# A change to a kernel

A Trainium2 kernel in raw Bass. Each change is traced through the code before it is run; then its result is given, and at the end why.

## The inputs

From the reference program:

~~~python
kernel_name = 'mk_seq_postln_d1_jaxref_r8_af33ec'
_drawn_inputs = setup_inputs
def setup_inputs(seed: int=0):
    np.random.seed(seed)
    _w = jnp.asarray
    def _L0_attn_setup():
        import jax, jax.numpy as jnp
        import numpy as np
        B, S, D = (4, 512, 128)
        key = jax.random.key(seed)
        ks = jax.random.split(key, 7)
        scale = 1.0 / np.sqrt(D)
        return {'x': jax.random.normal(ks[0], (B, S, D), dtype=jnp.float32), 'W_in': jax.random.normal(ks[1], (D, D), dtype=jnp.float32) * scale, 'W_select': jax.random.normal(ks[2], (D, D), dtype=jnp.float32) * scale, 'W_gate': jax.random.normal(ks[3], (D, D), dtype=jnp.float32) * scale, 'W_out': jax.random.normal(ks[4], (D, D), dtype=jnp.float32) * scale, 'W_delta': jax.random.normal(ks[5], (D, D), dtype=jnp.float32) * scale, 'log_a': jax.random.normal(ks[6], (D,), dtype=jnp.float32) * 0.1}
    _L0_attn_in = _L0_attn_setup()
    def _L0_ffn_setup():
        import jax, jax.numpy as jnp
        import numpy as np
        TOPK = 8
        BN_EPS = 1e-05
        key = jax.random.key(seed)
        ks = jax.random.split(key, 5)
        b, n, d = (2, 128, 128)
        h, nk, kd = (8, 32, 128)
        ne = nk * nk
        scale = 0.02
        return {'inputs': jax.random.normal(ks[0], (b, n, d), jnp.float32), 'gamma': jnp.ones((d,), jnp.float32), 'beta': jnp.zeros((d,), jnp.float32), 'w_q': jax.random.normal(ks[1], (2 * h * kd, d), jnp.float32) * scale, 'keys': jax.random.normal(ks[2], (h, nk, 2, kd), jnp.float32) * scale, 'key_in': jax.random.normal(ks[3], (ne, d), jnp.float32) * scale, 'key_out': jax.random.normal(ks[4], (ne, d), jnp.float32) * scale}
    _L0_ffn_in = _L0_ffn_setup()
    _d = {'L0_attn_x': _L0_attn_in['x'], 'L0_attn_W_in': _L0_attn_in['W_in'], 'L0_attn_W_select': _L0_attn_in['W_select'], 'L0_attn_W_gate': _L0_attn_in['W_gate'], 'L0_attn_W_out': _L0_attn_in['W_out'], 'L0_attn_W_delta': _L0_attn_in['W_delta'], 'L0_attn_log_a': _L0_attn_in['log_a'], 'L0_ffn_gamma': _L0_ffn_in['gamma'], 'L0_ffn_beta': _L0_ffn_in['beta'], 'L0_ffn_w_q': _L0_ffn_in['w_q'], 'L0_ffn_keys': _L0_ffn_in['keys'], 'L0_ffn_key_in': _L0_ffn_in['key_in'], 'L0_ffn_key_out': _L0_ffn_in['key_out']}
    _x0 = _d['L0_attn_x']
    _d['L0_attn_x'] = jax.random.normal(jax.random.fold_in(jax.random.key(seed), 1), (4, 1024, 128), dtype=_x0.dtype)
    del _x0
    return _d
def setup_inputs(seed=0):
    import zlib
    import numpy as np
    out = dict(_drawn_inputs(seed))
    spreads = {'L0_ffn_gamma': (1.0, 0.6), 'L0_ffn_beta': (0.0, 0.8)}
    factors = {'L0_attn_log_a': 7.388,
     'L0_ffn_w_q': 8.0,
     'L0_ffn_keys': 8.0,
     'L0_ffn_key_in': 8.0,
     'L0_ffn_key_out': 8.0}
    for name, (base, spread) in spreads.items():
        noise = np.random.default_rng([zlib.crc32(name.encode()), seed]).standard_normal(out[name].shape)
        drawn = base * np.exp(spread * noise) if base else spread * noise
        out[name] = jnp.asarray(drawn.astype(out[name].dtype))
    for name, factor in factors.items():
        out[name] = (out[name] * factor).astype(out[name].dtype)
    return out
~~~

## The kernel

This version passes the check below. Parts that the changes do not touch are left out, as marked.

~~~python
from contextlib import ExitStack
import concourse.bass as bass
from concourse import mybir
ALU = mybir.AluOpType
ACT = mybir.ActivationFunctionType
AX_X = mybir.AxisListType.X
F32 = mybir.dt.float32
F16 = mybir.dt.float16
U16 = mybir.dt.uint16
U32 = mybir.dt.uint32
I32 = mybir.dt.int32
P = 128
LN_EPS = 1e-5
BN_EPS = 1e-5
W_SCALE = 2.0 ** 14
REPLACED = -3.0e38
CODE_BASE = 128
def seqffn_kernel(nc, x, w_in, w_select, w_gate, w_out, w_delta, log_a, gamma, beta, w_q, keys,
                  key_in, key_out, out):
    B, S, D = x.shape
    H, NK, _, KD = keys.shape
    NE = NK * NK
    TOPK = 8
    T = B * S // P
    CH = 4
    CW = CH * P
    NCH = T // CH
    HALVES = S // CW
    ROWS = 2 * H
    NCAND = 20
    SL = H * TOPK
    JL, JH = 4, NK // 4
    assert D == P and KD == P and NK == 32 and H == 8 and NE == JH * P
    x_v = x.rearrange("b (n p) d -> p (b n) d", p=P)
    out_v = out.rearrange("b (n p) d -> p (b n) d", p=P)
    with ExitStack() as ctx:
        def sb(name, shape, dt=F32):
            return ctx.enter_context(nc.sbuf_tensor(name, shape, dt))
        def sem(name):
            return ctx.enter_context(nc.semaphore(name))
        psum = ctx.enter_context(nc.psum_tensor("psum", [P, 8 * 512], F32))
        def bank(i):
            return psum[:, i * 512:(i + 1) * 512]
        ident = sb("ident", [P, P])
        ident16 = sb("ident16", [P, P], F16)
        iota_i = sb("iota_i", [P, 2, NK, 2], I32)
        iota = sb("iota", [P, 2, NK, 2], F16)
# ... lines 48 to 52 left out
        trn = sb("trn", [P, 17, P])
        wq = sb("wq", [P, ROWS, P])
        ko = sb("ko", [P, JH, P])
        msim = sb("msim", [P, ROWS * NK])
        xs = sb("xs", [P, 2, CH, P])
        shared = sb("shared", [P, 9, 2, CW])
        xT, absd, lnd, sp, decay, tin, sel, gate, states = (shared[:, i] for i in range(9))
        st1 = sb("st1", [P, T, 6])
# ... lines 61 to 90 stand in the diff
        hotw = sb("hotw", [P, 2, 2, P // 2, NK, 2], F16)
        pev = shared[:, 0:4].rearrange("p a b w -> p (a b w)").rearrange("p (j t) -> p j t", j=NK)
        pt = sb("pt", [P, JH, CW])
        gl = shared[:, 4:8].rearrange("p a b w -> p (a b) w")
        zf = sb("zf", [P, CH, P])
        st2 = sb("st2", [P, CH, 6])
        mv2 = sb("mv2", [P, CH, 2])
        rstd2 = sb("rstd2", [P, CH])
        outb = sb("outb", [P, CH, P])
        words16 = words[:, :, :, :].rearrange("p w h c -> p w (h c)").bitcast(U16).rearrange(
            "p w (c s) -> p w c s", s=2)
        picked16 = picked[:, :, :, :].rearrange("p w h k -> p w (h k)").bitcast(U16).rearrange(
            "p w (k s) -> p w k s", s=2)
        ex16 = ex[:, :].bitcast(U16).rearrange("p (c s) -> p s c", s=2)
        exk16 = exk[:, :, :].rearrange("p h k -> p (h k)").bitcast(U16).rearrange(
# ... lines 106 to 112 stand in the diff
            xT_mm xT_evac z_delta z_in z_sel z_gate ln_done sp_raw sp_done decay_done tin_done
            sel_done gate_done upd_done scan_done gated y1_mm x1_sum st1_done mv1_done sd1 rstd1_done
            nrm x1T_mm x1T_evac bst_done x1_copy bmv_done bsd_done bsd_inv bsc_half bsc_mu bsc_done
            xn_done sim_mm sims_ready vals_done idx_done ixf_done cand_done top_done dif_done ex_done
            lo_done code_done marked_done hi_done picked_done exk_done codes_done z_done zinv_done
            wk_done whi_done wlo_done conv_done lists_mm lists_evac hoty_done hot_done hotlo_done
            p_mm p_evac relaid g_mm gelu_done a_done y2_mm zf_done st2_done mv2_done sd2 rstd2_done
            out_done stored""".split()
        s = {n: sem(n) for n in names}
        block = ctx.enter_context(nc.Block())
        def wait(eng, name, value):
            if isinstance(value, int) and value <= 0:
                return
            eng.wait_ge(s[name], value)
        def hold(eng, name, value):
            wait(eng, name, value)
            if not isinstance(value, int):
                eng.sem_inc(s["passed"], 1)
        @block.sync
        def _(sp_eng):
            for n, w in enumerate((w_delta, w_in, w_select, w_gate, w_out)):
                sp_eng.dma_start(nat[:, n, :], w).then_inc(s["ld_w"], 16)
            def batch_row(b):
                for k in range(HALVES):
                    wait(sp_eng, "x1_sum", b * 2)
                    wait(sp_eng, "xT_mm", b * 2)
                    sp_eng.dma_start(xs[:, k, :, :], x_v[:, bass.ds(b * (2 * CH) + k * CH, CH), :]).then_inc(
                        s[f"ld_x{k}"], 16)
            batch_row(0)
            with sp_eng.Fori(1, B) as b:
                batch_row(b)
            def relayout(q):
                hold(sp_eng, "p_evac", q * 4 + 4)
                wait(sp_eng, "a_done", q * JH)
                for c in range(4):
                    for jl in range(JL):
                        sp_eng.dma_start(pt[32 * jl:32 * jl + 32, :, c * P:(c + 1) * P],
                                         pev[32 * c:32 * c + 32, jl * JH:(jl + 1) * JH, :]).then_inc(s["relaid"], 16)
            def store(q):
# ... lines 152 to 162 stand in the diff
        def _(pool):
# ... lines 164 to 170 stand in the diff
                                   pattern=[[-1, P]], channel_multiplier=1).then_inc(s["c_ident"], 1)
            pool.iota(iota_i[:, 0], pattern=[[NK, NK], [0, 2]], base=0, channel_multiplier=0)
            pool.iota(iota_i[:, 1], pattern=[[1, NK], [0, 2]], base=0, channel_multiplier=0).then_inc(s["c_iota"], 1)
            def chunk_pair(b):
                for k in range(2):
                    wait(pool, "nrm", b * 2 + (k + 1))
                    pool.tensor_copy(x1[:, bass.ds(b * (2 * CH) + k * CH, CH), :], xs[:, k, :, :]).then_inc(s["x1_copy"], 1)
# ... lines 178 to 197 stand in the diff
            act.dma_start(cols[:, 1:2], gamma.rearrange("(d o) -> d o", o=1)).then_inc(s["ld_rest"], 16)
            act.dma_start(cols[:, 2:3], beta.rearrange("(d o) -> d o", o=1)).then_inc(s["ld_rest"], 16)
            for g in range(2):
                act.dma_start(nat[:, 5 + 2 * g:7 + 2 * g, :],
                              keys[4 * g:4 * g + 4].rearrange("h k p d -> (h k) p d")).then_inc(s["ld_keys"], 16)
            for jl in range(JL):
                for dst, src in ((nat[32 * jl:32 * jl + 32, 9:17, :], key_in), (ko[32 * jl:32 * jl + 32, :, :], key_out)):
                    act.dma_start(dst, src.rearrange("(i l h) d -> l i h d", l=JL, h=JH)[jl]).then_inc(s["ld_keys"], 16)
            act.dma_start(wq[:, :, :], w_q.rearrange("(r k) d -> k r d", k=P)).then_inc(s["ld_keys"], 16)
            def weights_out(g):
                n = min(4, 17 - 4 * g)
                act.wait_ge(s["w_trn"], g + 1)
                act.activation(trn[:, 4 * g:4 * g + n, :], b_w[g % 2][:, 0:n * P], ACT.Copy).then_inc(s["w_evac"], 1)
# ... lines 211 to 217 left out
            def batch_row(b):
                for k in range(2):
# ... lines 220 to 223 left out
                    act.activation(sp[:, k], absd[:, k], ACT.Exp, scale=-1.0).then_inc(s["decay_done"], 1)
                    wait(act, "decay_done", b * 8 + (3 * k + 2))
                    act.activation(lnd[:, k], sp[:, k], ACT.Ln, bias=1.0).then_inc(s["decay_done"], 1)
                    wait(act, "decay_done", b * 8 + (3 * k + 3))
                    act.nop().then_inc(s["ln_done"], 1)
                for k in range(2):
                    wait(act, "sp_done", b * 2 + (k + 1))
                    wait(act, "scan_done", b * 2)
                    act.activation(decay[:, k], sp[:, k], ACT.Exp, scale=neg_a[:, 0:1]).then_inc(s["decay_done"], 1)
# ... lines 233 to 241 left out
            with act.Fori(1, B) as b:
# ... lines 243 to 246 left out
            act.activation(msim[:, :], b_w[1], ACT.Copy).then_inc(s["m_evac"], 1)
            act.wait_ge(s["mv1_done"], 6)
            act.wait_ge(s["c_misc"], 1)
            act.activation(rstd1[:, :], mv1[:, :, 1], ACT.Sqrt, bias=eps[:, 0:1]).then_inc(s["sd1"], 1)
            def chunk_pair(b):
                for k in range(2):
                    wait(act, "x1T_mm", b * 2 + (k + 1))
                    act.activation(x1T[:, bass.ds(b * (2 * CW) + k * CW, CW)], b_in if k else b_delta,
                                   ACT.Copy).then_inc(s["x1T_evac"], 1)
            chunk_pair(0)
            with act.Fori(1, NCH // 2) as b:
                chunk_pair(b)
            act.wait_ge(s["bmv_done"], 1)
# ... lines 260 to 332 stand in the diff
        def _(dve):
            dve.wait_ge(s["c_iota"], 1)
            dve.tensor_copy(iota[:, :, :, :], iota_i[:, :, :, :]).then_inc(s["iota_done"], 1)
            def batch_row(b):
# ... lines 337 to 340 left out
                for k in range(2):
                    wait(dve, "ln_done", b * 2 + (k + 1))
                    dve.scalar_tensor_tensor(out=absd[:, k], in0=b_delta, scalar=0.0, in1=lnd[:, k],
                                             op0=ALU.max, op1=ALU.add).then_inc(s["sp_raw"], 1)
                    wait(dve, "sp_raw", b * 2 + (k + 1))
                    dve.tensor_scalar(sp[:, k], absd[:, k], 1e-4, None, ALU.max).then_inc(s["sp_done"], 1)
                for k in range(2):
                    wait(dve, "tin_done", b * 2 + (k + 1))
                    wait(dve, "sel_done", b * 2 + (k + 1))
                    dve.tensor_tensor(tin[:, k], tin[:, k], sel[:, k], ALU.mult).then_inc(s["upd_done"], 1)
                    wait(dve, "upd_done", b * 2 + (k + 1))
                    wait(dve, "decay_done", b * 8 + (7 + k))
                    dve.tensor_tensor_scan(states[:, k], decay[:, k], tin[:, k],
                                           0.0 if k == 0 else states[:, 0, CW - 1:CW],
                                           ALU.mult, ALU.add).then_inc(s["scan_done"], 1)
# ... lines 356 to 358 left out
                    dve.tensor_tensor(sel[:, k], states[:, k], gate[:, k], ALU.mult).then_inc(s["gated"], 1)
                for k in range(2):
                    wait(dve, "y1_mm", b * 2 + (k + 1))
                    at = b * (2 * CH) + k * CH
                    dve.tensor_tensor(x1[:, bass.ds(at, CH), :], b_y1.rearrange("p (t d) -> p t d", t=CH), xs[:, k],
                                      ALU.add).then_inc(s["x1_sum"], 1)
                    wait(dve, "x1_sum", b * 2 + (k + 1))
                    for t in range(CH):
                        dve.bn_stats(st1[:, bass.ds(at + t, 1), :], x1[:, bass.ds(at + t, 1), :]).then_inc(s["st1_done"], 1)
            batch_row(0)
            with dve.Fori(1, B) as b:
                batch_row(b)
            dve.wait_ge(s["st1_done"], T)
            dve.tensor_tensor(mv1[:, :, 0], st1[:, :, 1], st1[:, :, 4], ALU.add).then_inc(s["mv1_done"], 1)
            dve.tensor_tensor(mv1[:, :, 1], st1[:, :, 1], st1[:, :, 4], ALU.subtract).then_inc(s["mv1_done"], 1)
            dve.tensor_tensor(rstd1[:, :], st1[:, :, 2], st1[:, :, 5], ALU.add).then_inc(s["mv1_done"], 1)
            dve.wait_ge(s["mv1_done"], 3)
            dve.tensor_scalar(mv1[:, :, 0], mv1[:, :, 0], 0.5, None, ALU.mult).then_inc(s["mv1_done"], 1)
            dve.scalar_tensor_tensor(out=mv1[:, :, 1], in0=mv1[:, :, 1], scalar=0.25, in1=mv1[:, :, 1],
                                     op0=ALU.mult, op1=ALU.mult).then_inc(s["mv1_done"], 1)
            dve.wait_ge(s["mv1_done"], 5)
            dve.scalar_tensor_tensor(out=mv1[:, :, 1], in0=rstd1[:, :], scalar=1.0 / D, in1=mv1[:, :, 1],
                                     op0=ALU.mult, op1=ALU.add).then_inc(s["mv1_done"], 1)
# ... lines 382 to 384 left out
            def chunk_pair(b):
                for k in range(2):
                    wait(dve, "x1T_mm", b * 2)
                    wait(dve, "x1_copy", b * 2)
                    for t in range(CH):
                        n = b * (2 * CH) + (k * CH + t)
                        last = dve.tensor_scalar(xs[:, k, t:t + 1, :], x1[:, bass.ds(n, 1), :], mv1[:, bass.ds(n, 1), 0],
                                                 rstd1[:, bass.ds(n, 1)], ALU.subtract, ALU.mult)
                    last.then_inc(s["nrm"], 1)
                for k in range(2):
                    wait(dve, "x1T_evac", b * 2 + (k + 1))
                    dve.bn_stats(bst[:, bass.ds(b * 2 + k, 1), :], b_in if k else b_delta).then_inc(s["bst_done"], 1)
            chunk_pair(0)
            with dve.Fori(1, NCH // 2) as b:
                chunk_pair(b)
            dve.wait_ge(s["bst_done"], NCH)
            dve.bn_aggr(bmv[:, :], bst[:, :, :]).then_inc(s["bmv_done"], 1)
            dve.wait_ge(s["bsd_done"], 1)
            dve.reciprocal(bsd[:, :], bsd[:, :]).then_inc(s["bsd_inv"], 1)
            dve.wait_ge(s["bsd_inv"], 1)
            dve.tensor_tensor(bsc[:, 0:1], bsd[:, :], cols[:, 1:2], ALU.mult).then_inc(s["bsc_half"], 1)
            dve.wait_ge(s["bsc_half"], 1)
# ... lines 407 to 454 stand in the diff
                        in0=marked[:, :, :].rearrange("p h c -> p (h c)"), scalar=REPLACED / 2,
# ... lines 456 to 512 stand in the diff
                wait(dve, "zf_done", q + 1)
                for t in range(CH):
                    last = dve.bn_stats(st2[:, t, :], zf[:, t, :])
                last.then_inc(s["st2_done"], 1)
                hold(dve, "st2_done", q + 1)
                for t in range(CH):
                    last = dve.bn_aggr(mv2[:, t, :], st2[:, t, :])
                last.then_inc(s["mv2_done"], 1)
            def norm_out(q):
                wait(dve, "sd2", q + 1)
                dve.reciprocal(rstd2[:, :], rstd2[:, :]).then_inc(s["rstd2_done"], 1)
                wait(dve, "rstd2_done", q + 1)
                wait(dve, "stored", q * 16)
                for t in range(CH):
# ... lines 527 to 555 stand in the diff
        def _(pe):
            def weights(g):
                if g >= 2:
                    pe.wait_ge(s["w_evac"], g - 1)
                for n in range(4 * g, min(4 * g + 4, 17)):
                    last = pe.transpose(b_w[g % 2][:, (n % 4) * P:(n % 4 + 1) * P], nat[:, n, :], ident[:, :])
                last.then_inc(s["w_trn"], 1)
# ... lines 563 to 568 left out
            def batch_row(b):
                for k in range(2):
                    wait(pe, f"ld_x{k}", b * 16 + 16)
                    wait(pe, "xT_evac", b * 2 + k)
                    for t in range(CH):
                        last = pe.transpose(b_xT[:, t * P:(t + 1) * P], xs[:, k, t, :], ident[:, :])
                    last.then_inc(s["xT_mm"], 1)
                    wait(pe, "xT_evac", b * 2 + (k + 1))
                    for n, (to, done, used) in enumerate(((b_delta, "z_delta", "sp_raw"), (b_in, "z_in", "tin_done"),
                                                          (b_sel, "z_sel", "sel_done"), (b_gate, "z_gate", "gate_done"))):
                        wait(pe, used, b * 2 + k)
                        pe.matmul(to, trn[:, n, :], xT[:, k], start=True, stop=True).then_inc(s[done], 1)
                for k in range(2):
                    wait(pe, "gated", b * 2 + (k + 1))
                    wait(pe, "x1_sum", b * 2 + k)
                    for t in range(CH):
                        last = pe.matmul(b_y1[:, t * P:(t + 1) * P], sel[:, k, t * P:(t + 1) * P], trn[:, 4, :],
                                         start=True, stop=True)
                    last.then_inc(s["y1_mm"], 1)
            batch_row(0)
            with pe.Fori(1, B) as b:
# ... lines 590 to 593 left out
            for r in range(ROWS):
                p, h = r // H, r % H
                last = pe.matmul(b_w[1][:, r * NK:(r + 1) * NK], wq[:, r, :],
                                 trn[:, 5 + 2 * (h // 4) + p, (h % 4) * NK:(h % 4 + 1) * NK], start=True, stop=True)
            last.then_inc(s["m_mm"], 1)
            def chunk_pair(b):
                for k in range(2):
# ... lines 601 to 604 left out
                    for t in range(CH):
                        last = pe.transpose(to[:, t * P:(t + 1) * P], xs[:, k, t, :], ident[:, :])
                    last.then_inc(s["x1T_mm"], 1)
            chunk_pair(0)
            with pe.Fori(1, NCH // 2) as b:
# ... lines 610 to 626 stand in the diff
                for hf in range(2):
                    wait(pe, "hot_done", m * 2 + (hf + 1))
                    hold(pe, "hotlo_done", m * 2 + (hf + 1))
                    for g in range(32):
                        for c in (2 * hf, 2 * hf + 1):
                            tok = 32 * c + g
                            for tile in range(2):
                                rows = slice(64 * tile, 64 * tile + 64)
                                at = 1024 * tile + NK * g
                                for part in range(2):
                                    last = pe.matmul(psum[32 * c:32 * c + 32, at:at + NK],
                                                     hotx[rows, par, tok // 2, :, tok % 2],
                                                     hotw[rows, par, part, tok // 2, :, tok % 2],
# ... lines 640 to 648 stand in the diff
                wait(pe, "zf_done", q)
                for t in range(CH):
                    for jh in range(JH):
# ... lines 652 to 676 stand in the diff
_INS = ['L0_attn_x', 'L0_attn_W_in', 'L0_attn_W_select', 'L0_attn_W_gate', 'L0_attn_W_out', 'L0_attn_W_delta',
        'L0_attn_log_a', 'L0_ffn_gamma', 'L0_ffn_beta', 'L0_ffn_w_q', 'L0_ffn_keys', 'L0_ffn_key_in',
        'L0_ffn_key_out']
# ... lines 680 to 695 left out
~~~

## The check

Each version is built for the chip and then run in the instruction-level simulator with its race detector on. The run must end, and the outputs must be finite and agree with the reference within bounds. A version can fail by a data race, a semaphore race, a deadlock, NaN or inf, wrong values, a read of memory that it has not written, or a refusal by the build. The simulator fills memory that was never written with NaN and refuses most reads of bytes that still belong to an earlier tile. The race detector takes semaphore waits and drains, with what follows from them, as order. Queue order serves between TensorE's matmuls and transposes, except in the row-tile case below; on another engine it does not order a compute instruction's write after an earlier compute instruction's read, whatever the distance. It also counts as data races, when nothing orders them, two engines on one PSUM bank and 32-partition quadrant, reads included; two matmuls from different row tiles of one tiling mode into one bank and quadrant; and two Pool instructions in which different Q7 cores both read or both write the same 16 partitions, the cores being counted from each operand's start partition. A wait on an engine's compute instruction covers its earlier compute instructions. Most reads of SBUF or PSUM bytes last written under another tensor's name are refused, padding included.

## Change 1, to the kernel above

~~~diff
--- before.py
+++ after.py
@@ -61,30 +61,31 @@
         mv1 = sb("mv1", [P, T, 2])
         rstd1 = sb("rstd1", [P, T])
         x1 = sb("x1", [P, T, P])
-        x1T = sb("x1T", [P, (T + 2) * P])
+        x1T = sb("x1T", [P, (T + 4) * P])
         bst = sb("bst", [P, NCH, 6])
         bmv = sb("bmv", [P, 2])
         bsd = sb("bsd", [P, 1])
         bsc = sb("bsc", [P, 2])
+        RH = 2 * H
         xn = sb("xn", [P, 2, P])
         sims = sb("sims", [P, 2, ROWS, NK])
-        vals = sb("vals", [P, ROWS, TOPK])
-        idx = sb("idx", [P, ROWS, TOPK], U32)
-        ixf = sb("ixf", [P, H, TOPK])
-        cand = sb("cand", [P, H, NCAND])
-        code = sb("code", [P, H, NCAND])
-        top = sb("top", [P, H, TOPK])
-        dif = sb("dif", [P, H, NCAND])
-        ex = sb("ex", [P, H * NCAND])
-        marked = sb("marked", [P, H, NCAND])
-        words = sb("words", [P, 2, H, NCAND])
-        picked = sb("picked", [P, 2, H, TOPK])
-        exk = sb("exk", [P, H, TOPK])
-        zsum = sb("zsum", [P, H])
-        zinv = sb("zinv", [P, H])
-        wk = sb("wk", [P, H, TOPK])
-        codes = sb("codes", [P, 2, SL], U16)
-        lists = sb("lists", [P, 4, 2, SL], F16)
+        vals = sb("vals", [P, 2, RH, TOPK])
+        idx = sb("idx", [P, 2, RH, TOPK], U32)
+        ixf = sb("ixf", [P, RH, TOPK])
+        cand = sb("cand", [P, RH, NCAND])
+        code = sb("code", [P, RH, NCAND])
+        top = sb("top", [P, RH, TOPK])
+        dif = sb("dif", [P, RH, NCAND])
+        ex = sb("ex", [P, RH * NCAND])
+        marked = sb("marked", [P, RH, NCAND])
+        words = sb("words", [P, 2, RH, NCAND])
+        picked = sb("picked", [P, 2, RH, TOPK])
+        exk = sb("exk", [P, RH, TOPK])
+        zsum = sb("zsum", [P, RH])
+        zinv = sb("zinv", [P, RH])
+        wk = sb("wk", [P, RH, TOPK])
+        codes = sb("codes", [P, 2, 2 * SL], U16)
+        lists = sb("lists", [P, 4, 2 * SL], F16)
         listsT = sb("listsT", [P, 4, P], F16)
         hotx = sb("hotx", [P, 2, P // 2, NK, 2], F16)
         hoty = sb("hoty", [P, P // 2, NK, 2], F16)
@@ -106,7 +107,8 @@
             "p (k s) -> p s k", s=2)
         b_xT, b_delta, b_in, b_sel, b_gate, b_y1 = (bank(i) for i in range(6))
         b_w = (bank(6), bank(7))
-        b_sim, b_g, b_y2 = bank(4), bank(5), bank(6)
+        b_sim, b_y2 = (bank(4), bank(5)), bank(6)
+        b_g = tuple(bank(i) for i in range(4))
         b_lists = bank(7)[:, 0:256].bitcast(F16)
         names = """passed iota_done ld_w ld_keys ld_rest ld_x0 ld_x1 c_ident c_iota c_misc
             w_trn w_evac m_mm m_evac c_cols c_nega
@@ -152,11 +154,9 @@
                 wait(sp_eng, "out_done", q + 1)
                 sp_eng.dma_start(out_v[:, bass.ds(q * CH, CH), :], outb[:, :, :]).then_inc(s["stored"], 16)
             relayout(0)
-            with sp_eng.Fori(2, NCH) as q:
-                store(q - 2)
-                relayout(q - 1)
-            store(NCH - 2)
-            relayout(NCH - 1)
+            with sp_eng.Fori(1, NCH) as q:
+                relayout(q)
+                store(q - 1)
             store(NCH - 1)
             sp_eng.wait_ge(s["stored"], 16 * NCH)
         @block.gpsimd
@@ -164,7 +164,7 @@
             pool.memset(ident[:, :], 0.0)
             pool.memset(ident16[:, :], 0.0)
             pool.memset(eps[:, :], LN_EPS)
-            pool.memset(x1T[:, T * P:(T + 2) * P], 0.0).then_inc(s["c_misc"], 1)
+            pool.memset(x1T[:, T * P:(T + 4) * P], 0.0).then_inc(s["c_misc"], 1)
             pool.wait_ge(s["c_misc"], 1)
             for m in (ident, ident16):
                 pool.affine_select(out=m[:, :], in_=m[:, :], compare_op=ALU.not_equal, fill=1.0, base=0,
@@ -178,20 +178,36 @@
             chunk_pair(0)
             with pool.Fori(1, NCH // 2) as b:
                 chunk_pair(b)
-            def low_parts(q):
-                for par in range(2):
-                    for hf in range(2):
-                        g = slice(32 * hf, 32 * hf + 32)
-                        wait(pool, "hoty_done", q * 4 + (par * 2 + hf + 1))
-                        if hf == 0:
-                            wait(pool, "p_mm", q * 2 + (par - 1))
-                        w_lo = listsT[:, 3, 64 * hf:64 * hf + 64].rearrange("p (g s) -> p g s", s=2)
-                        pool.tensor_tensor(
-                            hotw[:, par, 1, g, :, :], hoty[:, g, :, :],
-                            w_lo.unsqueeze(2).to_broadcast([P, 32, NK, 2]), ALU.mult).then_inc(s["hotlo_done"], 1)
-            low_parts(0)
-            with pool.Fori(1, T // 4) as q:
-                low_parts(q)
+            def low_part(m, par, hf):
+                g = slice(32 * hf, 32 * hf + 32)
+                wait(pool, "hoty_done", m * 2 + (hf + 1))
+                if hf == 0:
+                    wait(pool, "p_mm", m - 1)
+                w_lo = listsT[:, 3, 64 * hf:64 * hf + 64].rearrange("p (g s) -> p g s", s=2)
+                pool.tensor_tensor(
+                    hotw[:, par, 1, g, :, :], hoty[:, g, :, :],
+                    w_lo.unsqueeze(2).to_broadcast([P, 32, NK, 2]), ALU.mult).then_inc(s["hotlo_done"], 1)
+            def weigh(q):
+                wait(pool, "relaid", q * 256 + 256)
+                for jh in range(JH):
+                    wait(pool, "gelu_done", q * JH + (jh + 1))
+                    by_token = gl[:, jh].rearrange("p (t c g) -> p t c g", t=CH, c=4)
+                    pool.tensor_tensor(by_token, pt[:, jh].rearrange("p (c t g) -> p t c g", c=4, t=CH), by_token,
+                                       ALU.mult).then_inc(s["a_done"], 1)
+            def quad(q, before):
+                if before:
+                    low_part(q * 2 - 1, 1, 0)
+                    low_part(q * 2 - 1, 1, 1)
+                low_part(q * 2, 0, 0)
+                if before:
+                    weigh(q - 1)
+                low_part(q * 2, 0, 1)
+            quad(0, False)
+            with pool.Fori(1, NCH) as q:
+                quad(q, True)
+            low_part(T // 2 - 1, 1, 0)
+            low_part(T // 2 - 1, 1, 1)
+            weigh(NCH - 1)
         @block.scalar
         def _(act):
             act.dma_start(cols[:, 0:1], log_a.rearrange("(d o) -> d o", o=1)).then_inc(s["ld_rest"], 16)
@@ -260,73 +276,81 @@
             act.activation(bsd[:, :], bmv[:, 1:2], ACT.Sqrt, bias=eps[:, 0:1]).then_inc(s["bsd_done"], 1)
             act.wait_ge(s["bsc_done"], 1)
             act.wait_ge(s["x1T_evac"], NCH)
-            def normed(n, par):
-                wait(act, "sim_mm", n - 1)
-                act.activation(xn[:, par], x1T[:, bass.ds(n * P, P)], ACT.Identity,
-                               bias=bsc[:, 1:2], scale=bsc[:, 0:1]).then_inc(s["xn_done"], 1)
-            def sims_out(n, par):
-                wait(act, "sim_mm", n + 1)
-                wait(act, "idx_done", n - 1)
-                act.activation(sims[:, par].rearrange("p r k -> p (r k)"), b_sim, ACT.Copy).then_inc(s["sims_ready"], 1)
-            def exps(n, par):
-                wait(act, "dif_done", n + 1)
-                wait(act, "lo_done", n)
+            def normed(m):
+                wait(act, "sim_mm", m * 2)
+                for t in range(2):
+                    last = act.activation(xn[:, t], x1T[:, bass.ds(m * (2 * P) + t * P, P)], ACT.Identity,
+                                          bias=bsc[:, 1:2], scale=bsc[:, 0:1])
+                    last.then_inc(s["xn_done"], 1)
+            def sims_out(m):
+                for t in range(2):
+                    wait(act, "sim_mm", m * 2 + (t + 1))
+                    wait(act, "idx_done", m * 2 - 1 + t)
+                    act.activation(sims[:, t].rearrange("p r k -> p (r k)"), b_sim[t], ACT.Copy).then_inc(
+                        s["sims_ready"], 1)
+            def exps(m):
+                wait(act, "dif_done", m + 1)
+                wait(act, "lo_done", m)
                 act.activation(ex[:, :], dif[:, :, :].rearrange("p h c -> p (h c)"), ACT.Exp).then_inc(s["ex_done"], 1)
-                wait(act, "ex_done", n + 1)
-                wait(act, "picked_done", n)
+                wait(act, "ex_done", m + 1)
+                wait(act, "picked_done", m)
                 act.activation(words16[:, :, :, 0], ex16, ACT.Copy).then_inc(s["lo_done"], 1)
-            def convert(n, par, m):
-                wait(act, "codes_done", n + 1)
+            def convert(m):
+                wait(act, "codes_done", m + 1)
                 wait(act, "lists_mm", m)
-                act.activation(lists[:, 0:2, par, :], codes[:, :, :], ACT.Copy).then_inc(s["conv_done"], 1)
+                act.activation(lists[:, 0:2, :], codes[:, :, :], ACT.Copy).then_inc(s["conv_done"], 1)
             def lists_out(m):
                 wait(act, "lists_mm", m + 1)
                 wait(act, "hot_done", m * 2)
                 wait(act, "hotlo_done", m * 2)
                 act.activation(listsT[:, :, :].rearrange("p f t -> p (f t)"), b_lists, ACT.Copy).then_inc(s["lists_evac"], 1)
-            def p_out(q, t):
-                wait(act, "p_mm", q * 2 + (t // 2 + 1))
-                wait(act, "relaid", q * 256)
-                src = psum[:, 1024 * (t % 2):1024 * (t % 2) + 1024].rearrange("p (g j) -> p j g", g=32)
-                act.activation(pev[:, :, 32 * t:32 * t + 32], src, ACT.Copy, scale=1.0 / W_SCALE).then_inc(s["p_evac"], 1)
+            def p_out(q, pair):
+                wait(act, "p_mm", q * 2 + (pair + 1))
+                if pair == 0:
+                    wait(act, "relaid", q * 256)
+                for t in range(2):
+                    src = psum[:, 1024 * t:1024 * t + 1024].rearrange("p (g j) -> p j g", g=32)
+                    at = 64 * pair + 32 * t
+                    act.activation(pev[:, :, at:at + 32], src, ACT.Copy, scale=1.0 / W_SCALE).then_inc(s["p_evac"], 1)
             def gelus(q):
+                wait(act, "y2_mm", q)
                 for jh in range(JH):
                     wait(act, "g_mm", q * JH + (jh + 1))
-                    wait(act, "y2_mm", q)
-                    act.activation(gl[:, jh], b_g, ACT.Gelu).then_inc(s["gelu_done"], 1)
+                    act.activation(gl[:, jh], b_g[jh % 4], ACT.Gelu).then_inc(s["gelu_done"], 1)
             def spread2(q):
                 wait(act, "mv2_done", q + 1)
                 wait(act, "out_done", q)
                 act.activation(rstd2[:, :], mv2[:, :, 1], ACT.Sqrt, bias=eps[:, 0:1]).then_inc(s["sd2"], 1)
-            def quad(q, pair_before, quad_before):
-                for t in range(4):
-                    n, par = q * 4 + t, t % 2
-                    exps(n, par)
-                    sims_out(n + 1, 1 - par)
-                    normed(n + 2, par)
-                    convert(n, par, q * 2 + t // 2)
-                    if t == 0 and quad_before:
-                        spread2(q - 2)
-                    if t == 2:
-                        lists_out(q * 2)
-                        if pair_before:
-                            p_out(q - 1, 2)
-                            p_out(q - 1, 3)
-                            gelus(q - 1)
-                p_out(q, 0)
-                p_out(q, 1)
-                lists_out(q * 2 + 1)
-            normed(0, 0)
-            normed(1, 1)
-            sims_out(0, 0)
+            def quad(q, before, before2):
+                if before:
+                    lists_out(q * 2 - 1)
+                    p_out(q - 1, 0)
+                sims_out(q * 2 + 1)
+                normed(q * 2 + 2)
+                exps(q * 2)
+                convert(q * 2)
+                lists_out(q * 2)
+                if before2:
+                    spread2(q - 2)
+                if before:
+                    p_out(q - 1, 1)
+                    gelus(q - 1)
+                sims_out(q * 2 + 2)
+                normed(q * 2 + 3)
+                exps(q * 2 + 1)
+                convert(q * 2 + 1)
+            normed(0)
+            sims_out(0)
+            normed(1)
             quad(0, False, False)
             quad(1, True, False)
             quad(2, True, True)
             with act.Fori(3, NCH) as q:
                 quad(q, True, True)
+            lists_out(T // 2 - 1)
+            p_out(NCH - 1, 0)
             spread2(NCH - 2)
-            p_out(NCH - 1, 2)
-            p_out(NCH - 1, 3)
+            p_out(NCH - 1, 1)
             gelus(NCH - 1)
             spread2(NCH - 1)
         @block.vector
@@ -407,48 +431,76 @@
             dve.tensor_tensor(bsd[:, :], bsc[:, 0:1], bmv[:, 0:1], ALU.mult).then_inc(s["bsc_mu"], 1)
             dve.wait_ge(s["bsc_mu"], 1)
             dve.tensor_tensor(bsc[:, 1:2], cols[:, 2:3], bsd[:, :], ALU.subtract).then_inc(s["bsc_done"], 1)
-            def select(n, par, m):
-                sim = sims[:, par]
-                hold(dve, "sims_ready", n + 1)
-                for r in range(ROWS):
-                    last = dve.max(vals[:, r, :], sim[:, r, :])
-                last.then_inc(s["vals_done"], 1)
-                hold(dve, "vals_done", n + 1)
-                for r in range(ROWS):
-                    last = dve.max_index(idx[:, r, :], vals[:, r, :], sim[:, r, :])
-                last.then_inc(s["idx_done"], 1)
-                vx, vy = vals[:, 0:H, :], vals[:, H:ROWS, :]
-                dve.tensor_tensor(cand[:, :, 0:8], vx[:, :, 0:1].to_broadcast([P, H, 8]), vy[:, :, :], ALU.add)
-                dve.tensor_tensor(cand[:, :, 8:12], vx[:, :, 1:2].to_broadcast([P, H, 4]), vy[:, :, 0:4], ALU.add)
+            def hot_slice(hf):
+                return slice(32 * hf, 32 * hf + 32)
+            def spread(f, hf):
+                v = listsT[:, f, 64 * hf:64 * hf + 64].rearrange("p (g s) -> p g s", s=2)
+                return v.unsqueeze(2).to_broadcast([P, 32, NK, 2])
+            def hot_y(m, hf):
+                wait(dve, "lists_evac", m + 1)
+                wait(dve, "hotlo_done", m * 2 - 1 + hf)
+                dve.tensor_tensor(hoty[:, hot_slice(hf)], iota[:, 1].unsqueeze(1).to_broadcast([P, 32, NK, 2]),
+                                  spread(1, hf), ALU.is_equal).then_inc(s["hoty_done"], 1)
+            def hot_x(m, par, hf):
+                wait(dve, "p_mm", m - 1)
+                dve.tensor_tensor(hotx[:, par, hot_slice(hf)], iota[:, 0].unsqueeze(1).to_broadcast([P, 32, NK, 2]),
+                                  spread(0, hf), ALU.is_equal)
+            def hot_w(m, par, hf):
+                wait(dve, "hoty_done", m * 2 + (hf + 1))
+                dve.tensor_tensor(hotw[:, par, 0, hot_slice(hf)], hoty[:, hot_slice(hf)], spread(2, hf),
+                                  ALU.mult).then_inc(s["hot_done"], 1)
+            def step(m, hot_par, hot_before, finish_quad=None):
+                for t in range(2):
+                    hold(dve, "sims_ready", m * 2 + (t + 1))
+                    for r in range(ROWS):
+                        p, h = r // H, r % H
+                        last = dve.max(vals[:, p, t * H + h, :], sims[:, t, r, :])
+                    last.then_inc(s["vals_done"], 1)
+                for t in range(2):
+                    hold(dve, "vals_done", m * 2 + (t + 1))
+                    for r in range(ROWS):
+                        p, h = r // H, r % H
+                        last = dve.max_index(idx[:, p, t * H + h, :], vals[:, p, t * H + h, :], sims[:, t, r, :])
+                    last.then_inc(s["idx_done"], 1)
+                vx, vy = vals[:, 0], vals[:, 1]
+                dve.tensor_tensor(cand[:, :, 0:8], vx[:, :, 0:1].to_broadcast([P, RH, 8]), vy, ALU.add)
+                dve.tensor_tensor(cand[:, :, 8:12], vx[:, :, 1:2].to_broadcast([P, RH, 4]), vy[:, :, 0:4], ALU.add)
                 dve.tensor_tensor(cand[:, :, 12:16].rearrange("p h (a b) -> p h a b", a=2),
-                                  vx[:, :, 2:4].unsqueeze(3).to_broadcast([P, H, 2, 2]),
-                                  vy[:, :, 0:2].unsqueeze(2).to_broadcast([P, H, 2, 2]), ALU.add)
-                dve.tensor_tensor(cand[:, :, 16:20], vx[:, :, 4:8], vy[:, :, 0:1].to_broadcast([P, H, 4]),
+                                  vx[:, :, 2:4].unsqueeze(3).to_broadcast([P, RH, 2, 2]),
+                                  vy[:, :, 0:2].unsqueeze(2).to_broadcast([P, RH, 2, 2]), ALU.add)
+                dve.tensor_tensor(cand[:, :, 16:20], vx[:, :, 4:8], vy[:, :, 0:1].to_broadcast([P, RH, 4]),
                                   ALU.add).then_inc(s["cand_done"], 1)
-                wait(dve, "idx_done", n + 1)
-                iy = idx[:, H:ROWS, :]
-                dve.tensor_scalar(ixf[:, :, :], idx[:, 0:H, :], float(CODE_BASE), None, ALU.add).then_inc(s["ixf_done"], 1)
-                hold(dve, "cand_done", n + 1)
-                for h in range(H):
-                    last = dve.max(top[:, h, :], cand[:, h, :])
+                wait(dve, "idx_done", m * 2 + 2)
+                iy = idx[:, 1]
+                dve.tensor_scalar(ixf[:, :, :], idx[:, 0], float(CODE_BASE), None, ALU.add).then_inc(s["ixf_done"], 1)
+                if hot_before:
+                    hot_y(m - 1, 0)
+                    hot_x(m - 1, hot_par, 0)
+                hold(dve, "cand_done", m + 1)
+                for r in range(RH):
+                    last = dve.max(top[:, r, :], cand[:, r, :])
                 last.then_inc(s["top_done"], 1)
-                wait(dve, "ixf_done", n + 1)
+                wait(dve, "ixf_done", m + 1)
                 for lo, hi, a, yb in ((0, 8, 0, iy), (8, 12, 1, iy[:, :, 0:4]), (12, 14, 2, iy[:, :, 0:2]),
                                       (14, 16, 3, iy[:, :, 0:2])):
-                    dve.scalar_tensor_tensor(out=code[:, :, lo:hi], in0=ixf[:, :, a:a + 1].to_broadcast([P, H, hi - lo]),
+                    dve.scalar_tensor_tensor(out=code[:, :, lo:hi], in0=ixf[:, :, a:a + 1].to_broadcast([P, RH, hi - lo]),
                                              scalar=float(NK), in1=yb, op0=ALU.mult, op1=ALU.add)
                 dve.scalar_tensor_tensor(out=code[:, :, 16:20], in0=ixf[:, :, 4:8], scalar=float(NK),
-                                         in1=iy[:, :, 0:1].to_broadcast([P, H, 4]), op0=ALU.mult,
+                                         in1=iy[:, :, 0:1].to_broadcast([P, RH, 4]), op0=ALU.mult,
                                          op1=ALU.add).then_inc(s["code_done"], 1)
-                wait(dve, "ex_done", n)
-                wait(dve, "top_done", n + 1)
-                dve.tensor_tensor(dif[:, :, :], cand[:, :, :], top[:, :, 0:1].to_broadcast([P, H, NCAND]),
+                wait(dve, "ex_done", m)
+                wait(dve, "top_done", m + 1)
+                dve.tensor_tensor(dif[:, :, :], cand[:, :, :], top[:, :, 0:1].to_broadcast([P, RH, NCAND]),
                                   ALU.subtract).then_inc(s["dif_done"], 1)
-                for h in range(H):
-                    last = dve.match_replace(marked[:, h, :], top[:, h, :], cand[:, h, :], REPLACED)
+                if hot_before:
+                    hot_w(m - 1, hot_par, 0)
+                for r in range(RH):
+                    last = dve.match_replace(marked[:, r, :], top[:, r, :], cand[:, r, :], REPLACED)
                 last.then_inc(s["marked_done"], 1)
-                wait(dve, "code_done", n + 1)
-                wait(dve, "marked_done", n + 1)
+                if hot_before:
+                    hot_y(m - 1, 1)
+                wait(dve, "code_done", m + 1)
+                wait(dve, "marked_done", m + 1)
                 for w in range(2):
                     last = dve.scalar_tensor_tensor(
                         out=words16[:, w, :, 1],
@@ -456,57 +508,38 @@
                         in1=code[:, :, :].rearrange("p h c -> p (h c)"),
                         op0=ALU.is_lt, op1=ALU.mult)
                 last.then_inc(s["hi_done"], 1)
-                wait(dve, "lo_done", n + 1)
-                hold(dve, "hi_done", n + 1)
+                if hot_before:
+                    hot_x(m - 1, hot_par, 1)
+                wait(dve, "lo_done", m + 1)
+                hold(dve, "hi_done", m + 1)
                 for w in range(2):
-                    for h in range(H):
-                        last = dve.max(picked[:, w, h, :], words[:, w, h, :])
+                    for r in range(RH):
+                        last = dve.max(picked[:, w, r, :], words[:, w, r, :])
                 last.then_inc(s["picked_done"], 1)
-                wait(dve, "conv_done", n)
-                wait(dve, "picked_done", n + 1)
+                if hot_before:
+                    hot_w(m - 1, hot_par, 1)
+                wait(dve, "conv_done", m)
+                wait(dve, "picked_done", m + 1)
                 dve.tensor_copy(exk16, picked16[:, :, :, 0]).then_inc(s["exk_done"], 1)
                 dve.tensor_scalar(codes[:, 0, :], picked16[:, 0, :, 1], NK * (NK - 1), None, ALU.bitwise_and)
+                wait(dve, "exk_done", m + 1)
+                dve.reduce_sum(zsum[:, :], exk[:, :, :], AX_X).then_inc(s["z_done"], 1)
                 dve.tensor_scalar(codes[:, 1, :], picked16[:, 0, :, 1], NK - 1, None,
                                   ALU.bitwise_and).then_inc(s["codes_done"], 1)
-                wait(dve, "exk_done", n + 1)
-                dve.reduce_sum(zsum[:, :], exk[:, :, :], AX_X).then_inc(s["z_done"], 1)
-                wait(dve, "z_done", n + 1)
+                wait(dve, "z_done", m + 1)
                 dve.reciprocal(zinv[:, :], zsum[:, :]).then_inc(s["zinv_done"], 1)
-                wait(dve, "zinv_done", n + 1)
+                wait(dve, "zinv_done", m + 1)
                 dve.scalar_tensor_tensor(out=wk[:, :, :], in0=exk[:, :, :], scalar=W_SCALE,
-                                         in1=zinv[:, :].unsqueeze(2).to_broadcast([P, H, TOPK]), op0=ALU.mult,
+                                         in1=zinv[:, :].unsqueeze(2).to_broadcast([P, RH, TOPK]), op0=ALU.mult,
                                          op1=ALU.mult).then_inc(s["wk_done"], 1)
                 wait(dve, "lists_mm", m)
-                wait(dve, "wk_done", n + 1)
+                wait(dve, "wk_done", m + 1)
                 flat = wk[:, :, :].rearrange("p h k -> p (h k)")
-                dve.tensor_copy(lists[:, 2, par, :], flat).then_inc(s["whi_done"], 1)
-                wait(dve, "whi_done", n + 1)
-                dve.tensor_tensor(lists[:, 3, par, :], flat, lists[:, 2, par, :], ALU.subtract).then_inc(s["wlo_done"], 1)
-            def one_hots(m, par):
-                if isinstance(m, int):
-                    wait(dve, "iota_done", 1)
-                wait(dve, "lists_evac", m + 1)
-                wait(dve, "p_mm", m - 1)
-                for hf in range(2):
-                    g = slice(32 * hf, 32 * hf + 32)
-                    def spread(f):
-                        v = listsT[:, f, 64 * hf:64 * hf + 64].rearrange("p (g s) -> p g s", s=2)
-                        return v.unsqueeze(2).to_broadcast([P, 32, NK, 2])
-                    wait(dve, "hotlo_done", m * 2 - 1 + hf)
-                    dve.tensor_tensor(hoty[:, g], iota[:, 1].unsqueeze(1).to_broadcast([P, 32, NK, 2]), spread(1),
-                                      ALU.is_equal).then_inc(s["hoty_done"], 1)
-                    dve.tensor_tensor(hotx[:, par, g], iota[:, 0].unsqueeze(1).to_broadcast([P, 32, NK, 2]), spread(0),
-                                      ALU.is_equal)
-                    wait(dve, "hoty_done", m * 2 + (hf + 1))
-                    dve.tensor_tensor(hotw[:, par, 0, g], hoty[:, g], spread(2), ALU.mult).then_inc(s["hot_done"], 1)
-            def weigh(q):
-                wait(dve, "relaid", q * 256 + 256)
-                for jh in range(JH):
-                    wait(dve, "gelu_done", q * JH + (jh + 1))
-                    by_token = gl[:, jh].rearrange("p (t c g) -> p t c g", t=CH, c=4)
-                    dve.tensor_tensor(by_token, pt[:, jh].rearrange("p (c t g) -> p t c g", c=4, t=CH), by_token,
-                                      ALU.mult).then_inc(s["a_done"], 1)
+                dve.tensor_copy(lists[:, 2, :], flat).then_inc(s["whi_done"], 1)
+                wait(dve, "whi_done", m + 1)
+                dve.tensor_tensor(lists[:, 3, :], flat, lists[:, 2, :], ALU.subtract).then_inc(s["wlo_done"], 1)
             def residual(q):
+                wait(dve, "out_done", q)
                 wait(dve, "y2_mm", q + 1)
                 dve.tensor_tensor(zf[:, :, :], b_y2.rearrange("p (t d) -> p t d", t=CH), x1[:, bass.ds(q * CH, CH), :],
                                   ALU.add).then_inc(s["zf_done"], 1)
@@ -527,29 +560,24 @@
                     last = dve.tensor_scalar(outb[:, t, :], zf[:, t, :], mv2[:, t, 0:1], rstd2[:, t:t + 1],
                                              ALU.subtract, ALU.mult)
                 last.then_inc(s["out_done"], 1)
-            def quad(q, pair_before, quad_before):
-                select(q * 4, 0, q * 2)
-                if quad_before:
+            def quad(q, before, before2):
+                step(q * 2, 1, before)
+                if before2:
                     residual(q - 2)
-                if pair_before:
-                    one_hots(q * 2 - 1, 1)
-                select(q * 4 + 1, 1, q * 2)
-                if quad_before:
+                step(q * 2 + 1, 0, True)
+                if before2:
                     norm_out(q - 2)
-                select(q * 4 + 2, 0, q * 2 + 1)
-                one_hots(q * 2, 0)
-                select(q * 4 + 3, 1, q * 2 + 1)
-                if pair_before:
-                    weigh(q - 1)
             quad(0, False, False)
             quad(1, True, False)
             quad(2, True, True)
             with dve.Fori(3, NCH) as q:
                 quad(q, True, True)
+            for hf in range(2):
+                hot_y(T // 2 - 1, hf)
+                hot_x(T // 2 - 1, 1, hf)
+                hot_w(T // 2 - 1, 1, hf)
             residual(NCH - 2)
-            one_hots(T // 2 - 1, 1)
             norm_out(NCH - 2)
-            weigh(NCH - 1)
             residual(NCH - 1)
             norm_out(NCH - 1)
         @block.tensor
@@ -610,17 +638,17 @@
                 chunk_pair(b)
             pe.wait_ge(s["m_evac"], 1)
             pe.wait_ge(s["x1T_evac"], NCH)
-            def scores(n, par):
-                wait(pe, "xn_done", n + 1)
-                wait(pe, "sims_ready", n)
-                pe.matmul(b_sim, xn[:, par], msim[:, :], start=True, stop=True).then_inc(s["sim_mm"], 1)
+            def scores(m):
+                for t in range(2):
+                    wait(pe, "xn_done", m * 2 + (t + 1))
+                    wait(pe, "sims_ready", m * 2 - 1 + t)
+                    pe.matmul(b_sim[t], xn[:, t], msim[:, :], start=True, stop=True).then_inc(s["sim_mm"], 1)
             def lists_turned(m):
-                wait(pe, "conv_done", m * 2 + 2)
-                wait(pe, "wlo_done", m * 2 + 2)
+                wait(pe, "conv_done", m + 1)
+                wait(pe, "wlo_done", m + 1)
                 wait(pe, "lists_evac", m)
                 for f in range(4):
-                    last = pe.transpose(b_lists[:, f * P:(f + 1) * P],
-                                        lists[:, f, :, :].rearrange("p t s -> p (t s)"), ident16[:, :])
+                    last = pe.transpose(b_lists[:, f * P:(f + 1) * P], lists[:, f, :], ident16[:, :])
                 last.then_inc(s["lists_mm"], 1)
             def scatter(m, par):
                 hold(pe, "p_evac", m * 2)
@@ -640,9 +668,11 @@
                                                      start=(part == 0), stop=(part == 1))
                 last.then_inc(s["p_mm"], 1)
             def experts_in(q):
+                wait(pe, "p_evac", q * 4 + 4)
                 for jh in range(JH):
-                    wait(pe, "gelu_done", q * JH + jh)
-                    pe.matmul(b_g, trn[:, 9 + jh, :],
+                    if jh >= 4:
+                        wait(pe, "gelu_done", q * JH + (jh - 3))
+                    pe.matmul(b_g[jh % 4], trn[:, 9 + jh, :],
                               x1T[:, bass.ds(q * CW, CW)], start=True, stop=True).then_inc(s["g_mm"], 1)
             def experts_out(q):
                 wait(pe, "a_done", q * JH + JH)
@@ -652,25 +682,28 @@
                         last = pe.matmul(b_y2[:, t * P:(t + 1) * P],
                                          gl[:, jh, t * P:(t + 1) * P], ko[:, jh, :], start=(jh == 0), stop=(jh == JH - 1))
                 last.then_inc(s["y2_mm"], 1)
-            def quad(q, pair_before):
-                scores(q * 4 + 1, 1)
-                scores(q * 4 + 2, 0)
-                if pair_before:
+            def quad(q, before, before2):
+                if before:
+                    lists_turned(q * 2 - 1)
+                scores(q * 2 + 1)
+                if before2:
+                    experts_out(q - 2)
+                if before:
                     scatter(q * 2 - 1, 1)
                 lists_turned(q * 2)
-                scores(q * 4 + 3, 1)
-                scores(q * 4 + 4, 0)
-                if pair_before:
+                scores(q * 2 + 2)
+                if before:
                     experts_in(q - 1)
+                    wait(pe, "gelu_done", (q - 1) * JH + JH)
                 scatter(q * 2, 0)
-                lists_turned(q * 2 + 1)
-                if pair_before:
-                    experts_out(q - 1)
-            scores(0, 0)
-            quad(0, False)
-            quad(1, True)
-            with pe.Fori(2, NCH) as q:
-                quad(q, True)
+            scores(0)
+            quad(0, False, False)
+            quad(1, True, False)
+            quad(2, True, True)
+            with pe.Fori(3, NCH) as q:
+                quad(q, True, True)
+            lists_turned(T // 2 - 1)
+            experts_out(NCH - 2)
             scatter(T // 2 - 1, 1)
             experts_in(NCH - 1)
             experts_out(NCH - 1)
~~~

### Trace

1. Hunks in order, with T=32, CH=4, NCH=8, CW=512, JH=8, so 16 pairs m=0..15.
- Buffers: `x1T` grows to T+4 blocks. `vals`, `idx`, `cand` … `wk` and `codes` now hold two token tiles (RH=16). `lists` becomes `[P, 4, 128]`.
- PSUM: `b_sim` is banks 4 and 5, `b_y2` bank 6, `b_g` banks 0-3, which scatter also uses.
- SP: `relayout(q)` comes before `store(q - 1)`.
- Pool: longer memset; `low_part` split up; `weigh` moved here from DVE.
- ACT: `normed`, `sims_out`, `exps`, `convert` work per pair; `p_out` takes a pair; `gelus` rotates four banks; quad order changed.
- DVE: `select` and `one_hots` become `step` with hot pieces woven in; the `iota_done` wait goes; `residual` gains `out_done`.
- PE: paired scores, new waits in `experts_in` and before scatter, `experts_out` one quad later.

2. Space. Bytes per partition: constants and iotas 1536; `nat` (17 blocks are used) and `trn` 17408; `wq`, `ko`, `msim`, `xs` 18432; `shared` 36864; `st1`, `mv1`, `rstd1` 1152; `x1` 16384; `x1T` 18432; `bst` to `bsc` 212; `xn`, `sims` 5120. That is 115540. `vals` to `wk` add 14208, giving 129748. `codes`, `lists`, `listsT` add 2560, the hot tensors 57344, `pt` 16384, and `zf` to `outb` 4240, giving 210276. The Trainium skill's SBUF page gives about 208 KiB usable, 212992. The left-out declarations include the small `cols`, `eps`, `neg_a`. About 2.7 KB remains, so it fits as far as printed lines show.

3. Are the tail indices in bounds? The last `normed(q * 2 + 3)` has m=17, reading columns 4352 to 4608 = 36*128, exactly the end of `x1T`. Blocks 32-35 are zeroed by `pool.memset(x1T[:, T * P:(T + 4) * P], 0.0)`, and ACT waits on `c_misc`. It waits for `sim_mm` 34; scores 0..16 give 34. `sims_out(16)` waits for `idx_done` 31 and 32; pairs 0..15 give 32.

4. Score buffers. `scores(m)` waits for `sims_ready` 2m-1+t, which is the evacuation of `b_sim[t]` for m-1. `sims_out` waits for `idx_done` 2m-1+t, the last reader of `sims[:, t]` for m-1; both tiles' `max` calls precede any `max_index`. `xn` is rewritten after `sim_mm` 2m. Banks 4 and 5 are used by one engine each at a time. Their phase-one readers precede `xn_done` through `bmv_done`.

5. DVE against itself, since queue order does not protect writes after reads. `vals`: readers end at `cand_done`, held. `idx` and `ixf`: readers end at `code_done`, waited. `cand` and `top`: `marked_done`. `marked` and `code`: `hi_done`. `words`: `picked_done`, which ACT also waits for before the low halves. `dif` waits for `ex_done` m. `picked` is read by `codes[:, 1, :]`, now after `reduce_sum`; its read is covered by the later `zinv_done` wait. `exk`, `zsum`, `zinv` are covered by `wk_done`. The last reads of `wk` and `lists[:, 2]` precede the next step's `vals_done` hold. Reads after writes: `exk_done`, `z_done`, `zinv_done`, `wk_done`, `whi_done` each stand before their use.

6. Is `iota` still ordered without `iota_done`? The DVE copy is early, and DVE later waits on its own `sp_raw`; a wait covers earlier instructions of that engine. Ordered.

7. Layout. Row `t * H + h` gives list entry (t, h, k), the same 128 entries as the old (par, slot). In scatter, rows 64*tile match t. `p_out` pair 0 writes columns 0 and 32, pair 1 writes 64 and 96, as before. `p_evac` rises by 4 a quad.

8. Hot tensors. `hot_y(m, hf)` waits for `hotlo_done` 2m-1+hf, exactly `low_part(m-1, hf)`. The previous DVE `hot_w` read is a step earlier, with own waits between. `hot_x` waits for `p_mm` m-1, meaning scatter(m-2) has left this `par`. `hot_w` follows on DVE; Pool makes the same wait at hf 0. `lists_out(m)` waits for `hot_done` and `hotlo_done` 2m, so all readers of `listsT` for m-1 are finished, the `hot_x` ones included.

9. Shared banks 0-3. `experts_in(q-1)` waits for `p_evac` 4q, so scatter(2q-1) has been read. For jh>=4, `gelu_done` q*8+jh-3 frees bank jh%4. Does scatter(2q) collide with gelu reads? `wait(pe, "gelu_done", (q - 1) * JH + JH)` stands before it. The later scatter(2q+1) waits for `p_evac` 4q+2. Row tiles 0 and 1 of scatter keep banks 0-1 and 2-3 apart, and semaphores separate scatter from the full-array matmuls both ways.

10. Pool `weigh`. It reads `pt` and `gl` in SBUF, legal for GpSimd, all from partition 0, so each Q7 core keeps its own 16 partitions. `gl` is updated through one identical pattern. `relaid` q*256+256 and `gelu_done` precede it. `relayout(q)` waits for `a_done` 8q before overwriting `pt`. Each relayout also starts after the previous 256 were reached, so the DMA count cannot be met by others. `gelus(q)` waits for `y2_mm` q, so gl's PE readers are finished.

11. Output side. `experts_out(q)` waits for `zf_done` q for bank 6. `residual(q)` waits for `out_done` q, so `zf` and `mv2` are free. The sqrt read of `mv2` is covered by `sd2` in the earlier `norm_out`.

12. Deadlock, middle quad q. ACT `lists_out(2q-1)` needs PE `lists_turned(2q-1)`, first in its quad, which needs the previous step's lists. `sims_out(2q+1)` needs scores(2q+1), whose `xn` came last quad. `exps(2q)` frees DVE for the second half of step(2q); then scatter(2q-1), `lists_turned(2q)` and scores(2q+2) run. `spread2(q-2)` needs `residual(q-2)`, which needs `experts_out(q-2)`, before that scatter on PE and fed by Pool's `weigh(q-2)` in the prior quad. `p_out(q-1, 1)` then releases `experts_in` and the gelus, and ACT reaches `exps(2q+1)`. Pool's `weigh(q-1)` stands before `low_part(2q, 0, 1)`; it needs only gelus(q-1) and relayout(q-1), neither needing that low part. No cycle.

13. First and last quads. Quad 0 needs scores(0), `normed(1)` and `sims_out(0)`, all issued ahead. Quad 1 skips `spread2`; its gelus wait for `y2_mm` 0. Quad 2 needs `y2_mm` 1 from `experts_out(0)`, with `a_done` 8 from Pool's quad 1. At the end, `lists_turned(15)`, ACT `lists_out(15)` (hot counts 30), DVE's hot pieces, then `residual(6)` on `experts_out(6)` (`a_done` 56). Scatter(15) waits for `p_evac` 30, and `p_out(7, 1)` for `p_mm` 16. SP's relayout(7) needs `p_evac` 32 and `a_done` 56, and does not sit behind `store(6)`. The counts close.

14. Weighing: no fault was found. The riskiest new access is the gelu and expert use of banks 0-3 beside scatter, closed by the `p_evac` wait in `experts_in` and the `gelu_done` wait before `scatter(q * 2, 0)`. The residual risk is the tight space and the left-out lines. The forecast is a pass.

Verdict before the run: it passes the check (chance of passing: 87 in 100).

### Result

The version passed the check.

## Why change 1 passed

A near version failed with a data race:

~~~text
RaceCondition: Single-core race (core 0)
WRITE(zf) without proper synchronization with prior op READ(zf) which is DVE instruction #2716, but this WRITE is only synchronized with DVE instructions through #2715.
Prior Instruction I-2876 : DVE TensorScalarPtr wait:S[stored]>=96 out=[dt.float32@outb_set:[[512, 128], [1, 128]]] in=[dt.float32@zf_set:[[512, 128], [1, 128]], dt.float32@mv2_set:[[8, 128], [1, 1]], dt.float32@rstd2_set:[[4, 128], [1, 1]]] op0=AluOpType.subtract reverse0=False op1=AluOpType.mult reverse1=False apply_transpose=False is_tensor_scalar_addr=False is_scalar_tensor_tensor=False is_tensor_tensor_scan=False negate_second_output=False 
[cut]
~~~

From that version to this one:

~~~diff
--- before.py
+++ after.py
@@ -540,4 +540,5 @@
                 dve.tensor_tensor(lists[:, 3, :], flat, lists[:, 2, :], ALU.subtract).then_inc(s["wlo_done"], 1)
             def residual(q):
+                wait(dve, "out_done", q)
                 wait(dve, "y2_mm", q + 1)
                 dve.tensor_tensor(zf[:, :, :], b_y2.rearrange("p (t d) -> p t d", t=CH), x1[:, bass.ds(q * CH, CH), :],
~~~

The easiest place to break is the reuse of `zf`. At the end `norm_out(NCH - 2)` is followed directly by `residual(NCH - 1)`, which rewrites `zf` while the four `tensor_scalar` reads of it may be unfinished. `wait(dve, "out_done", q)` at the head of `residual` orders them, since `out_done` is incremented by the last of those reads.

The near version lacks only that line. Its message names a DVE read of `zf` carrying `S[stored]>=96`. From `wait(dve, "stored", q * 16)` that is q=6, so `norm_out(NCH - 2)`. The unordered write is therefore most likely `residual(NCH - 1)`; the cut message does not print it. Order reached only #2715, likely the `reciprocal` covered by `rstd2_done`, one short of read #2716.

In the kernel before the change, `weigh(NCH - 1)` stood on DVE between the two. Its `a_done` increments fed `experts_out`, whose `y2_mm` `residual` waits for, so the reads were ordered through PE. The change moves `weigh` to Pool and that chain no longer passes DVE. In the loop quads a whole `step` with DVE self-waits lies between. The deciding rule comes from the stated check: DVE queue order does not order a write after an earlier read.

On a chip. No chip run of this version is shown, and a pass in the simulator leaves that open.

The trace in hindsight. The forecast was right. Step 11 decided it: "`residual(q)` waits for `out_done` q, so `zf` and `mv2` are free". It did not note that moving `weigh` off DVE makes this wait necessary in the tail, and step 14 named banks 0-3 as the riskiest place instead. Recounts agree: 210276 bytes, `x1T` end at 4608, `sim_mm` 34, `relaid` q*256+256, `p_evac` 30 and 32, `a_done` 56. The run settles the doubts over space with the left-out declarations in step 2, and over deadlock in steps 12 and 13, for the simulator. Step 2 rested partly on left-out lines.

To carry over. When work moves from one engine to another, list which buffer reuses on the old engine were ordered only through that work's increments, and check the tail after the loop, where two calls stand back to back, for a wait on the last reader.
